# A change to a kernel

A Trainium2 kernel in raw Bass. Each change is traced through the code before it is run; then its result is given, and at the end why.

## The inputs

From the reference program:

~~~python
kernel_name = 'mk_gnn_resnorm_d4_gnn_r32_e9d445'
~~~

The reference program's inputs, by name, type and shape:

~~~text
x: float32 [50000, 128]
src: int32 [25000]
dst: int32 [25000]
edge_attr_64: float32 [25000, 64]
edge_weight: float32 [25000]
L0_gnn_W_fc: float32 [128, 128]
L0_gnn_w_attn: float32 [16]
L0_gnn_bias: float32 [128]
L1_gnn_W_src: float32 [128, 128]
L1_gnn_W_dst: float32 [128, 128]
L1_gnn_attn: float32 [8, 16]
L1_gnn_W_out: float32 [128, 128]
L1_gnn_b_out: float32 [128]
L1_gnn_gamma: float32 [128]
L1_gnn_beta: float32 [128]
L2_gnn_Ws: float32 [3, 128, 128]
L2_gnn_att_src: float32 [3, 128]
L2_gnn_att_dst: float32 [3, 128]
L2_gnn_bias: float32 [3, 128]
L3_gnn_W1: float32 [320, 256]
L3_gnn_b1: float32 [256]
L3_gnn_W2: float32 [256, 128]
L3_gnn_b2: float32 [128]
~~~

## The kernel

This version passes the check below. Parts that the changes do not touch are left out, as marked.

~~~python
import concourse.bass as bass
from concourse import mybir
from contextlib import ExitStack
fp32 = mybir.dt.float32
i32 = mybir.dt.int32
bf16 = mybir.dt.bfloat16
ALU = mybir.AluOpType
ACT = mybir.ActivationFunctionType
AX = mybir.AxisListType
P = 128
N_NODES = 50000
N_EDGES = 25000
D = 128
HEADS = 8
HD = D // HEADS
J = -(-N_EDGES // P)
SLOTS = P * J
ET = 4
EG = J // ET
NT = 8
NGRP = -(-N_NODES // (P * NT))
NPAD = NGRP * P * NT
TAIL = (N_NODES - (NGRP - 1) * P * NT) // NT
EXT = D + 2
ROWS = SLOTS + N_NODES
# ... lines 26 to 31 stand in the diff
    def __init__(self, eng, sem):
        self.base = sem.base if isinstance(sem, From) else 0
        self.sem = sem.sem if isinstance(sem, From) else sem
        self.eng, self.off, self.n = eng, self.base, 0
    def start(self, g, per, shift=0):
        self.off, self.n, self.per = g * per + (shift + self.base), 0, per
    def finish(self):
        assert self.n == self.per, (self.n, self.per)
    def inc(self, ins):
        self.n += 1
        ins.then_inc(self.sem, 1)
    def sync(self):
        hold(self.eng, self.sem, self.off + self.n)
    def fused(self):
        self.eng.wait_ge(self.sem, self.off + self.n)
    def link(self, ins):
        self.inc(ins)
        self.sync()
class From:
    def __init__(self, sem, base):
        self.sem, self.base = sem, base
def hold(eng, sem, value):
    if isinstance(sem, From):
        sem, value = sem.sem, value + sem.base
    eng.wait_ge(sem, value)
    if not isinstance(value, int):
        eng.nop(nofuse=True)
def load_store(load, store, eng):
    load(0, 0, 0, True)
    load(1, 1, 0, True)
    for g in range(2):
        store(g, g, 0, True)
        load(g + 2, g, 1, False)
    with eng.Fori(1, PAIRS - 1) as t:
        for b in range(2):
            store(t * 2 + b, b, t, False)
            load(t * 2 + b + 2, b, t + 1, False)
    store(EG - 3, 0, PAIRS - 1, False)
# ... lines 70 to 90 stand in the diff
    body(0, 0, 0, True)
    body(1, 1, 0, True)
    with eng.Fori(1, PAIRS) as t:
        body(t * 2, 0, t, False)
        body(t * 2 + 1, 1, t, False)
    body(EG - 1, 0, PAIRS, False)
def build(nc, x, src, dst, ew, ea, w0t, w_attn, bias0, w_src, w_dst, attn, w_out, b_out, gamma, beta,
          w2, a_src, a_dst, b2, w31, b31, w32, b32, out):
    ctx = ExitStack()
    with ctx:
        def sb(name, shape, dt=fp32):
            return ctx.enter_context(nc.sbuf_tensor(name, shape, dt))
        def sem(name):
            return ctx.enter_context(nc.semaphore(name))
        def two(name):
            return [sem(f"{name}{b}") for b in range(2)]
# ... lines 107 to 114 left out
        acc = dram("acc", (N_NODES + P, D))
# ... lines 116 to 125 left out
        cont = sb("cont", [P, J + 1])
# ... lines 127 to 139 left out
        gsrc = sb("gsrc", [P, J], i32)
# ... lines 141 to 146 left out
        cur2 = sb("cur2", [P, 2, ET], i32)
# ... lines 148 to 166 left out
        H = sb("H", [P, J, EXT])
        S = sb("S", [P, HEADS, J])
        F = sb("F", [P, HEADS, J])
        B = sb("B", [P, HEADS, J])
# ... lines 171 to 179 left out
        bufa = sb("bufa", [P, 2, NT, D])
        bufb = sb("bufb", [P, 2, NT, D])
        bufc = sb("bufc", [P, NT, D])
        bufd = sb("bufd", [P, NT, D])
# ... lines 184 to 187 left out
        w0a = bufd[:, 2, :]
# ... lines 189 to 191 left out
        srep = bufd[:, ET:2 * ET, :]
# ... lines 193 to 195 left out
        real = sb("real", [P, J])
        spare = sb("spare", [P, 1])
        spare_i = sb("spare_i", [P, 1], i32)
# ... lines 199 to 205 stand in the diff
        def dense_buf(n):
# ... lines 207 to 212 stand in the diff
        def bc(ap, n):
            return ap.unsqueeze(1).broadcast_to([P, n, D])
        def rows4(ap, g):
            return ap[0:SLOTS, :].rearrange("(p j) w -> p j w", p=P)[:, bass.ds(g * ET, ET), :]
        def node_rows(ap, g, off=0, parts=P):
            return ap[bass.ds(off + g * (P * NT), parts * NT), :].rearrange("(p r) w -> p r w", r=NT)
# ... lines 219 to 225 left out
        s_gmap = two("s_rows_looked_up")
        K6, K5 = range(6), range(5)
        s_ga = [two(f"s_gathered{k}_") for k in K6]
        s_idx = sem("s_indices_copied")
        at = [0]
        def idx(n):
            at[0] += n * EG
            return From(s_idx, at[0] - n * EG)
        gi0, s_scq, s_mapq, gi1, gi2, gi3, gi4, s_asq, gi5 = (idx(n) for n in (2, 2, 2, 2, 1, 1, 1, 1, 2))
# ... lines 235 to 238 left out
        s_he = [sem(f"s_h_kept{k}") for k in K5]
        s_sv = [sem(f"s_scored{k}") for k in (0, 1)]
        s_xst = two("s_x0dst_stored")
        s_sm = [sem(f"s_softmax{k}") for k in K5]
# ... lines 243 to 249 stand in the diff
        s_z = sem("s_slot_z")
        s_xo = [sem(f"s_slot_out{k}") for k in K5]
        s_sg = {k: sem(f"s_slot_sigmoid{k}") for k in (2, 3, 4)}
        s_ct = {k: sem(f"s_slot_turned{k}") for k in (1, 2, 3)}
# ... lines 254 to 256 left out
        s_wt, s_we, s_wm = sem("s_agg_turned"), sem("s_agg_T_kept"), sem("s_wout_product")
        s_rc = {k: sem(f"s_slot_rstd{k}") for k in (0, 1, 4)}
        s_rc2 = sem("s_slot_rstd_second")
        s_cs = [two(f"s_slots_stored{k}_") for k in K5]
        s_asc = two("s_acc_rows_scattered")
# ... lines 262 to 265 left out
        s_A = [sem(f"s_dense_A{n}") for n in range(5)]
        s_Bm = [sem(f"s_dense_B{m}") for m in range(3)]
        s_rd = [sem(f"s_dense_rstd{n}") for n in range(4)]
# ... lines 269 to 274 left out
        s_dx1 = two("s_x1_stored")
        s_dx3 = two("s_x3_stored")
        s_dt2 = [sem(f"s_t2_stored{m}") for m in range(3)]
        s_el = two("s_edge_attr_loaded")
        s_ma = sem("s_message_act")
        s_mp = sem("s_message_pe")
        s_mv = sem("s_message_dve")
        s_add = sem("s_messages_added")
        s_fl = two("s_final_loaded")
        s_fs = two("s_final_stored")
        s_fv = sem("s_final_dve")
        s_fv2 = sem("s_final_out")
        s_fr = sem("s_final_rstd")
# ... lines 288 to 294 stand in the diff
        DB = [1, 1, 2 + 2 * NT]
        mark = {}
        block = ctx.enter_context(nc.Block())
        N_LOADS = 26
        heads = [HEADS, HEADS, 1, 1, 1]
        @block.vector
        def _(dve):
            v = nc.vector
            c = Chain(dve, s_vset)
            for t, val in ((half, -0.5), (zero, 0.0), (one, 1.0)):
# ... lines 305 to 367 left out
            def spread(c, to, val, k_moved, sem_moved, name):
# ... lines 369 to 380 left out
            def stats(c, src_of, n, which, b):
                c.sync()
                for i in range(n):
                    c.inc(v.bn_stats(st[:, which, i, :], src_of(i)))
                c.sync()
                for i in range(n):
                    c.inc(v.bn_aggr(mvs[:, which, b, i, :], st[:, which, i, :]))
            def scale(c, src_of, dst_of, n, which, b):
                for i in range(n):
                    c.inc(v.tensor_scalar(dst_of(i), src_of(i), mvs[:, which, b, i, 0:1], rs[:, which, b, i:i + 1],
                                          ALU.subtract, ALU.mult))
            def softmax(k):
# ... lines 393 to 447 left out
                c.link(v.tensor_tensor(S[:, 0:nh, :], S[:, 0:nh, :], B[:, 0:nh, :], ALU.subtract))
                if k >= 2:
                    c.link(v.tensor_tensor(es[:], es[:], B[:, 0, :], ALU.subtract))
# ... lines 451 to 453 left out
                for h in hs:
                    c.inc(v.tensor_tensor_scan(F[:, h, :], cont[:, 0:J], S[:, h, :], 0.0, ALU.mult, ALU.add))
                c.sync()
                mark[f"sums{k}"] = c.n
# ... lines 458 to 485 stand in the diff
                c.link(v.tensor_copy(Cf[:, 0:D + nh], PS[0][:, 0:D + nh]))
                mark[f"cf{k}"] = c.n
# ... lines 488 to 498 left out
            def slot_update(k):
                def quad(t, b):
                    return t[:, b * ET:(b + 1) * ET, :]
                def aggregate(g, b, r, first):
                    c = Chain(dve, s_agg[k])
                    c.start(g, AGG[k])
                    hold(dve, s_cl[k][b], r * CLD[k] + CLD[k])
                    for i in range(ET):
                        hj = H[:, bass.ds(g * ET + i, 1), 0:D].rearrange("p a f -> p (a f)")
                        c.inc(v.scalar_tensor_tensor(hj, Cf[:, 0:D], firstm[:, bass.ds(g * ET + i, 1)], hj, ALU.mult, ALU.add))
                    c.sync()
                    if k >= 2:
                        for i in range(ET):
# ... lines 512 to 523 stand in the diff
                        c.inc(v.tensor_tensor(to, hg, B[:, 0, bass.ds(g * ET, ET)].unsqueeze(2).broadcast_to([P, ET, D]), ALU.mult))
                    else:
                        c.inc(v.tensor_tensor(to.rearrange("p j (h f) -> p j h f", f=HD),
                                              hg.rearrange("p j (h f) -> p j h f", f=HD),
                                              B[:, :, bass.ds(g * ET, ET)].rearrange("p h j -> p j h").unsqueeze(3).broadcast_to([P, ET, HEADS, HD]),
                                              ALU.mult))
                    if k == 0:
                        c.sync()
                        c.link(v.tensor_tensor(to, to, bufa[:, b, 0:ET, :], ALU.add))
                        c.inc(v.tensor_tensor(to, to, bc(bias_bc[:], ET), ALU.add))
                        stats(c, lambda i: bufc[:, b * ET + i, :], ET, 0, b)
# ... lines 535 to 582 left out
                def out2(g, b, r, first):
# ... lines 584 to 591 left out
                def y4(g, b, r, first):
# ... lines 593 to 598 left out
                    c.link(v.tensor_tensor(t, bufa[:, b, 0:ET, :], quad(bufd, b), ALU.add))
                    c.inc(v.tensor_tensor(t, t, bufa[:, b, ET:2 * ET, :], ALU.add))
                    stats(c, lambda i: bufb[:, b, ET + i, :], ET, 0, b)
                    c.finish()
                def out4(g, b, r, first):
                    c = Chain(dve, s_xo[4])
                    c.start(g, ET)
                    hold(dve, s_rc[4], g * 2 + 2)
                    hold(dve, s_y[4], g * (2 + 2 * ET) + 2 + 2 * ET)
                    stored_before(g, b, r, first)
                    scale(c, lambda i: bufb[:, b, ET + i, :], lambda i: bufb[:, b, i, :], ET, 0, b)
# ... lines 610 to 618 stand in the diff
                hold(dve, s_mm[0], g + 1)
                v.tensor_copy(S[:, :, bass.ds(g * ET, ET)].rearrange("p h j -> p j h"),
                              PS[6 + b][:, 0:ET * HEADS].rearrange("p (j h) -> p j h", h=HEADS)).then_inc(s_sv[0], 1)
            groups(dve, score0)
            scan_messages(0, softmax(0))
            slot_update(0)
            def dense_a1(g, b, r, first):
                c = Chain(dve, s_A[0])
                c.start(g, DA1)
                hold(dve, s_da_, g + 1)
                stats(c, lambda i: da[:, b, i, :], NT, 0, b)
# ... lines 630 to 667 left out
            def dense_b(m):
                def body(g, b, r, first):
                    c = Chain(dve, s_Bm[m])
                    c.start(g, DB[m])
                    hold(dve, s_dS[m], g * 3 + 3)
                    if m == 0:
                        hold(dve, s_A[3], g * DA4 + DA4)
                        if not first:
                            hold(dve, s_dN, g * NT - NT)
                    else:
                        hold(dve, s_Bm[m - 1], g * DB[m - 1] + DB[m - 1])
                    c.inc(v.tensor_tensor(dxm[:, b], dx2[:, b] if m == 0 else dxm[:, b], dsig[:, m], ALU.add))
                    if m == 2:
                        c.sync()
                        c.inc(v.tensor_tensor(dxm[:, b], dxm[:, b], dx2[:, b], ALU.add))
                        stats(c, lambda i: dxm[:, b, i, :], NT, 3, b)
                    c.finish()
# ... lines 685 to 703 left out
            def dedup(g, b, r, first):
# ... lines 705 to 720 left out
                c.link(v.tensor_tensor(cnt[:], cnt[:], real[:, bass.ds(g * ET, ET)], ALU.mult))
# ... lines 722 to 728 left out
                c.finish()
            groups(dve, dedup)
            dve.wait_ge(s_mv, EG * MV)
# ... lines 732 to 750 stand in the diff
            def move(to, of, sem_):
                a.activation(to, of, ACT.Copy).then_inc(sem_, 1)
            act.wait_ge(s_ld, 16 * N_LOADS)
            act.wait_ge(s_vset, 4)
            a.activation(lew[:], lew[:], ACT.Ln, bias=one[:, 0:1]).then_inc(s_aset, 1)
            def project(k):
                def body(g, b, r, first):
                    hold(act, s_tr[k], g + 1)
                    if not first:
                        hold(act, s_mm[k], g - 1)
                    move(bufT[:, b, 0:ET, :], PS[b][:, :].rearrange("p (j f) -> p j f", f=P), s_ev[k])
                    move(bufT[:, b, ET:2 * ET, :], PS[2 + b][:, :].rearrange("p (j f) -> p j f", f=P), s_ev[k])
                    hold(act, s_mm[k], g + 1)
                    move(H[:, bass.ds(g * ET, ET), 0:D], PS[4 + b][:, :].rearrange("p (j f) -> p j f", f=D), s_he[k])
                    if k == 1:
                        if not first:
                            hold(act, s_sv[1], g * 3 - 3)
                        a.activation(bufb[:, b, 0:ET, :], PS[6 + b][:, :].rearrange("p (j f) -> p j f", f=D),
                                     ACT.Copy, scale=0.2).then_inc(s_he[1], 1)
                groups(act, body)
            def exps(k):
                nh = heads[k]
                act.wait_ge(s_sm[k], mark[f"exp{k}"])
                a.activation(S[:, 0:nh, :], S[:, 0:nh, :], ACT.Exp).then_inc(s_exp, 1)
                if k >= 2:
                    a.activation(es[:], es[:], ACT.Exp).then_inc(s_exp, 1)
            def slot_update(k):
                if k == 0:
                    return
                def turn_agg(g, b, r, first):
                    hold(act, s_wt, g + 1)
                    if not first:
                        hold(act, s_wm, g)
                    move(bufT[:, 0, 0:ET, :], PS[0][:, :].rearrange("p (j f) -> p j f", f=P), s_we)
                def sigmoid(g, b, r, first):
# ... lines 786 to 793 stand in the diff
                        hold(act, s_cm[k], g)
                    move(bufT[:, 1, 0:ET, :], PS[1][:, :].rearrange("p (j f) -> p j f", f=P), s_ce[k])
                    hold(act, s_cm[k], g + 1)
# ... lines 797 to 802 left out
                    move(sdt[:, bass.ds(g * ET, 3), :], r3[:, :, D:EXT], s_cr[k])
                    move(sdt[:, bass.ds(g * ET + 3, 1), :], r4[:, :, D:EXT], s_cr[k])
# ... lines 805 to 808 left out
            def dense_m(m):
                banks = 5 if m == 0 else 2
                def body(g, b, r, first):
                    for q in range(2):
                        hold(act, s_dT[m], g * 2 + q + 1)
                        if q == 0 and not (isinstance(g, int) and g == 0):
                            hold(act, s_dM[m], g * 3)
                        move(dT[:, m, q * ET:(q + 1) * ET, :], PS[q][:, :].rearrange("p (j f) -> p j f", f=P), s_dE[m])
                    if not (isinstance(g, int) and g == 0):
                        hold(act, s_Bm[m], g * DB[m])
                        hold(act, s_dt2[m], g * 16)
                    for q, w in enumerate((3, 3, 2)):
                        hold(act, s_dM[m], g * 3 + q + 1)
                        a.activation(dsig[:, m, 3 * q:3 * q + w, :],
                                     PS[banks + q][:, 0:w * EXT].rearrange("p (j e) -> p j e", e=EXT)[:, :, 0:D],
                                     ACT.Sigmoid).then_inc(s_dS[m], 1)
                    for q, w in enumerate((3, 3, 2)):
                        move(trow[:, m, 3 * q:3 * q + w, :],
                             PS[banks + q][:, 0:w * EXT].rearrange("p (j e) -> p j e", e=EXT), s_dR[m])
                return body
            def dense_scale(g, b, r, first):
# ... lines 830 to 832 left out
                for i in range(NT):
                    a.activation(dx3[:, b, i, :], dxm[:, b, i, :], ACT.Identity, scale=rs[:, 3, b, i:i + 1],
                                 bias=nmr[:, b, i:i + 1]).then_inc(s_dN, 1)
            project(0)
            exps(0)
            act.wait_ge(s_agg[0], EG * AGG[0])
            skewed(act, [(dense_m(2), 3), (dense_m(0), 2), (dense_scale, 3), (dense_m(1), 2)])
            for q in range(2):
                act.wait_ge(s_cs[0][q], (PAIRS + 1 - q) * CST[0])
                act.wait_ge(s_dx1[q], (PAIRS + 1 - q) * 16)
                act.wait_ge(s_dx3[q], (PAIRS + 1 - q) * 32)
# ... lines 844 to 850 left out
            for k in (2, 3, 4):
                act.wait_ge(s_agg[k - 1], EG * AGG[k - 1])
# ... lines 853 to 858 left out
                for q in range(2):
                    act.wait_ge(s_cs[k - 1][q], (PAIRS + 1 - q) * CST[k - 1])
                slot_update(k)
            for q in range(2):
                act.wait_ge(s_cs[4][q], (PAIRS + 1 - q) * CST[4])
                act.wait_ge(s_asc[q], (PAIRS + 1 - q) * 64)
            def message(g, b, r, first):
# ... lines 866 to 870 left out
                for q in range(2):
                    a.activation(bufT[:, 1, q * ET:(q + 1) * ET, :], PS[4 + q][:, :].rearrange("p (j f) -> p j f", f=P),
                                 ACT.Relu, bias=b31c[:, q:q + 1]).then_inc(s_ma, 1)
                hold(act, s_mp, g * MP + 3)
                move(bufd[:, 0:ET, :], PS[6][:, :].rearrange("p (j f) -> p j f", f=D), s_ma)
                hold(act, s_mp, g * MP + 4)
                if not first:
# ... lines 878 to 883 stand in the diff
            def mm(to, w, m, start=True, stop=True):
                return t.matmul(to, w, m, start=start, stop=stop)
            pe.wait_ge(s_pset, 9)
            pe.wait_ge(s_vset, mark["rep"])
            t.transpose(PS[0][:, 0:P], bufc[:, 0, :], ident[:])
            t.transpose(PS[0][:, P:2 * P], bufc[:, 1, :], ident[:])
            for n in range(4):
                last = t.transpose(PS[1][0:8, n * P:(n + 1) * P], crep[:, n, :], ident[:])
            last.then_inc(s_eset, 1)
# ... lines 893 to 896 left out
            def project(k):
                def body(g, b, r, first):
                    hold(pe, s_ga[k][b], r * 128 + 128)
                    for i in range(ET):
                        t.transpose(PS[b][:, i * P:(i + 1) * P], bufa[:, b, i, :], ident[:])
                    for i in range(ET):
                        last = t.transpose(PS[2 + b][:, i * P:(i + 1) * P], bufa[:, b, ET + i, :], ident[:])
                    last.then_inc(s_tr[k], 1)
                    hold(pe, s_ev[k], g * 2 + 2)
                    if not first:
                        hold(pe, s_he[k], (g - 1) * (k + 1))
                        hold(pe, s_sv[k], g - 1 if k == 0 else g * 3 - 5)
                    for i in range(ET):
                        xs, xd = bufT[:, b, i, :], bufT[:, b, ET + i, :]
                        o = PS[4 + b][:, i * D:(i + 1) * D]
                        if k == 0:
                            e = PS[6 + b][:, i * HEADS:(i + 1) * HEADS]
                            mm(o, xs, w0[:, 0:D])
                            mm(e, xs, w0[:, D:D + HEADS], stop=False)
                            last = mm(e, xd, w0[:, D:D + HEADS], start=False)
                        else:
                            e = PS[6 + b][:, i * D:(i + 1) * D]
                            mm(o, xs, wsrc[:])
                            mm(e, xs, wsrc[:], stop=False)
                            last = mm(e, xd, wdst[:], start=False)
                    last.then_inc(s_mm[k], 1)
                groups(pe, body)
            def softmax(k):
                nh = heads[k]
# ... lines 926 to 928 left out
                for d in "fb":
                    pe.wait_ge(s_sm[k], mark[f"col{d}{k}"])
                    t.transpose(PS[0][0:nh, 0:P], colv[:, 0:nh], ident[:]).then_inc(s_moved, 1)
# ... lines 932 to 938 stand in the diff
                for i in range(n):
                    o = PS[to + i // 3][:, (i % 3) * EXT:(i % 3 + 1) * EXT]
                    mm(o, xT(i), wext[:, m, :], stop=False)
                    last = mm(o, ones3[:], b3[:, m, :], start=False)
                return last
            def slot_update(k):
                if k in (0, 4):
                    return
                def turn_agg(g, b, r, first):
                    hold(pe, s_agg[1], g * AGG[1] + AGG[1])
                    if not (isinstance(g, int) and g == 0):
                        hold(pe, s_we, g)
                    for i in range(ET):
                        last = t.transpose(PS[0][:, i * P:(i + 1) * P], bufc[:, b * ET + i, :], ident[:])
                    last.then_inc(s_wt, 1)
                def times_wout(g, b, r, first):
# ... lines 955 to 957 left out
                    for i in range(ET):
                        o = PS[2][:, i * D:(i + 1) * D]
                        mm(o, bufT[:, 0, i, :], wout[:], stop=False)
                        last = mm(o, ones3[:], b3[:, 3, 0:D], start=False)
                    last.then_inc(s_wm, 1)
                def turn_out(g, b, r, first):
# ... lines 964 to 966 left out
                    for i in range(ET):
                        last = t.transpose(PS[1][:, i * P:(i + 1) * P], bufb[:, b, i, :], ident[:])
                    last.then_inc(s_ct[k], 1)
# ... lines 970 to 978 left out
            def dense_m(m):
                banks = 5 if m == 0 else 2
                def body(g, b, r, first):
                    hold(pe, s_A[3] if m == 0 else s_Bm[m - 1], g * (DA4 if m == 0 else 1) + (DA4 if m == 0 else 1))
                    before = {0: (2, 1), 1: (0, 0), 2: (1, 0)}[m]
                    for q in range(2):
                        if m == 0:
                            if not (isinstance(g, int) and g == 0):
                                hold(pe, s_dE[2], g * 2 - 2 + q + 1)
                        elif m == 1:
                            hold(pe, s_dE[0], g * 2 + q + 1)
                        else:
                            if isinstance(g, int) and g == EG - 1:
                                hold(pe, s_dE[1], g * 2 + q + 1)
                            else:
                                hold(pe, s_dE[1], g * 2 + q + 1)
                        for i in range(ET):
                            xi = (dx2 if m == 0 else dxm)[:, b, q * ET + i, :]
                            last = t.transpose(PS[q][:, i * P:(i + 1) * P], xi, ident[:])
                        last.then_inc(s_dT[m], 1)
                    if m == 0:
                        if not (isinstance(g, int) and g == 0):
                            hold(pe, s_dR[0], g * 3)
                    elif m == 1:
                        if not (isinstance(g, int) and g == 0):
                            hold(pe, s_dR[2], g * 3)
                    else:
                        hold(pe, s_dR[1], g * 3 + 3)
                    for i in range(NT):
                        if i % ET == 0:
                            hold(pe, s_dE[m], g * 2 + i // ET + 1)
                        o = PS[banks + i // 3][:, (i % 3) * EXT:(i % 3 + 1) * EXT]
                        mm(o, dT[:, m, i, :], wext[:, m, :], stop=False)
                        last = mm(o, ones3[:], b3[:, m, :], start=False)
                        if i in (2, 5, 7):
                            last.then_inc(s_dM[m], 1)
# ... lines 1015 to 1030 left out
            def message(g, b, r, first):
# ... lines 1032 to 1034 left out
                for i in range(ET):
# ... lines 1036 to 1039 left out
                    last = t.transpose(PS[3][:, at], srep[:, i, :], ident[:])
                last.then_inc(s_mp, 1)
                hold(pe, s_ma, g * MA + 3)
                for q in range(2):
# ... lines 1044 to 1047 left out
                    last = mm(o, w31c[:, at], eaT, start=False)
                last.then_inc(s_mp, 1)
                hold(pe, s_ma, g * MA + 5)
                for i in range(ET):
# ... lines 1052 to 1054 left out
                    last = mm(o, ones3[:], b3[:, 4, 0:D], start=False)
                last.then_inc(s_mp, 1)
                hold(pe, s_ma, g * MA + 6)
                hold(pe, s_mv, g * MV + mark["same"])
                for i in range(ET):
                    last = mm(PS[7][:, i * D:(i + 1) * D], bufc[:, i, :], bufd[:, i, :])
                last.then_inc(s_mp, 1)
            groups(pe, message)
        @block.gpsimd
        def _(pool):
# ... lines 1065 to 1085 left out
            def fetch(table, idx, to, cur_, b, sem_):
# ... lines 1087 to 1090 left out
            def gather2(k, table, isrc, idst, free):
                def body(g, b, r, first):
                    c = Chain(pool, s_gi[k])
                    c.start(g, 2)
                    if not first:
                        hold(pool, s_ga[k][b], r * 128)
                        free(g, b, r)
                    c.inc(q.tensor_copy(cur[:, b, :], isrc[:, bass.ds(g * ET, ET)]))
                    c.inc(q.tensor_copy(cur2[:, b, :], idst[:, bass.ds(g * ET, ET)]))
                    c.sync()
                    fetch(table, None, lambda i: bufa[:, b, i, :], cur, b, s_ga[k][b])
                    fetch(table, None, lambda i: bufa[:, b, ET + i, :], cur2, b, s_ga[k][b])
# ... lines 1103 to 1108 left out
            for b in range(2):
                pool.wait_ge(s_ga[0][b], (PAIRS + 1 - b) * 128)
            def scatter_slots(g, b, r, first):
# ... lines 1112 to 1118 left out
                for i in range(ET):
                    q.indirect_dma_start(out=slot_of_node[:, :], out_offset=bass.IndirectOffsetOnAxis(ap=cur[:, b, i:i + 1], axis=0),
                                         in_=cur2[:, b, i:i + 1], in_offset=None, bounds_check=N_NODES - 1,
                                         oob_is_err=False).then_inc(s_scat[b], 16)
            groups(pool, scatter_slots)
            for b in range(2):
                pool.wait_ge(s_scat[b], (PAIRS + 1 - b) * 64)
            def look_up(g, b, r, first):
                c = Chain(pool, s_mapq)
                c.start(g, 2, -g if first else -2)
                if not first:
                    hold(pool, s_gmap[b], r * 64)
                    c.inc(q.tensor_copy(gsrc[:, bass.ds(g * ET - 2 * ET, ET)], cur2[:, b, :]))
# ... lines 1132 to 1155 stand in the diff
            def dense_a(g, b, r, first):
                hold(pool, s_dl[b], r * 16 + 16)
                if not first:
                    hold(pool, s_A[1], g * DA2 - DA2)
                q.tensor_tensor(da[:, b], dx[:, b], bc(bias_bc[:], NT), ALU.add).then_inc(s_da_, 1)
            def dense_t(g, b, r, first):
                hold(pool, s_A[1], g * DA2 + DA2)
                if not first:
                    hold(pool, s_A[2], g * DA3 - DA3)
                q.tensor_tensor(dt_[:, b], dx1[:, b], bc(bet_bc[:], NT), ALU.add).then_inc(s_dtt, 1)
# ... lines 1166 to 1172 stand in the diff
            stored(0)
            for b in range(2):
                pool.wait_ge(s_dx1[b], (PAIRS + 1 - b) * 16)
                pool.wait_ge(s_dx3[b], (PAIRS + 1 - b) * 32)
            for m in range(3):
                pool.wait_ge(s_dt2[m], EG * 16)
            groups(pool, gather2(1, t1[:, :], gsrc, gdst, lambda g, b, r: hold(pool, s_tr[1], g - 1)))
            for b in range(2):
                pool.wait_ge(s_ga[1][b], (PAIRS + 1 - b) * 128)
            skewed(pool, [(root(s_y[1], 1 + 2 * ET, s_rc[1], 0, ET), 0), (root(s_z, Z1, s_rc2, 1, ET), 0)])
            for k in (2, 3, 4):
# ... lines 1184 to 1193 left out
                for b in range(2):
                    pool.wait_ge(s_ga[k][b], (PAIRS + 1 - b) * 64)
# ... lines 1196 to 1209 left out
            skewed(pool, [(root(s_y[4], 2 + 2 * ET, s_rc[4], 0, ET), 0), (scatter_acc, 1)])
            for b in range(2):
                pool.wait_ge(s_asc[b], (PAIRS + 1 - b) * 64)
            stored(4)
            g2 = gather2(5, t3[:, :], gsrc, gdst, lambda g, b, r: hold(pool, s_mp, g * MP - 2 * MP + 1))
            def add(g, b, r, first):
                hold(pool, s_ma, g * MA + MA)
                hold(pool, s_mv, g * MV + mark["idx"])
                for i in range(ET):
                    q.indirect_dma_start(out=acc[:, :], out_offset=bass.IndirectOffsetOnAxis(ap=idx_add[:, b, i:i + 1], axis=0),
# ... lines 1220 to 1226 stand in the diff
            def load(to, of, slow=False):
                n_loads[0] += 1
                sp.dma_start(to, of, allow_slow_non_contiguous=slow).then_inc(s_ld, 16)
# ... lines 1230 to 1233 left out
            load(wa_bc[:], w_attn.unsqueeze(0).broadcast_to([P, HD]))
            load(bias_bc[:], bias0.unsqueeze(0).broadcast_to([P, D]))
# ... lines 1236 to 1258 left out
            sp.dma_start(acc[N_NODES:N_NODES + P, :], ident[:]).then_inc(s_accp, 16)
            def keep_dst(g, b, r, first):
                hold(sp, s_ga[0][b], r * 128 + 128)
                sp.dma_start(rows4(x0_dst, g), bufa[:, b, ET:2 * ET, :]).then_inc(s_xst[b], 16)
            groups(sp, keep_dst)
            def all_of(pair, per):
                for b in range(2):
                    sp.wait_ge(pair[b], (PAIRS + 1 - b) * per)
            def slots(k):
                def load_(g, b, r, first):
                    if not first:
                        hold(sp, *[(s_agg[0], (g - 1) * AGG[0]), (s_z, (g - 1) * Z1), (s_xo[2], g - 1), (s_xo[3], g - 1),
                                   (s_y[4], (g - 1) * (2 + 2 * ET))][k])
                    def get(to, of):
                        sp.dma_start(to, rows4(of, g)).then_inc(s_cl[k][b], 16)
                    get(bufa[:, b, 0:ET, :], [x0_dst, t1, x2s[0], x2s[1], x2s[2]][k])
                    if k >= 2:
                        get(gbuf[:, b, :, :], t2[k - 2])
                    if k == 4:
                        get(bufa[:, b, ET:2 * ET, :], x2s[0])
                def store(g, b, r, first):
                    hold(sp, s_xo[k], g * XO[k] + XO[k])
                    sp.dma_start(rows4([t1, x2s[0], x2s[1], x2s[2], t3][k], g), bufb[:, b, 0:ET, :]).then_inc(s_cs[k][b], 16)
                    if k in (1, 2, 3):
                        hold(sp, s_cr[k], g * 4 + 4)
                        sp.dma_start(rows4(t2[k - 1], g), trow[:, b, 0:ET, :]).then_inc(s_cs[k][b], 16)
                skewed(sp, [(load_, 0), (store, [2, 4, 3, 3, 3][k])])
# ... lines 1286 to 1289 left out
            sp.wait_ge(s_agg[0], EG * AGG[0])
            def dense_load(g, b, r, first):
                parts = TAIL if isinstance(g, int) and g == EG - 1 else P
                if not first:
                    hold(sp, s_da_, g - 1)
                sp.dma_start(dx[0:parts, b, :, :], node_rows(x, g, 0, parts)).then_inc(s_dl[b], 16)
            def parts_of(g):
                return TAIL if isinstance(g, int) and g == EG - 1 else P
            def store_x1(g, b, r, first):
                n = parts_of(g)
                hold(sp, s_A[1], g * DA2 + DA2)
                sp.dma_start(node_rows(t1, g, SLOTS, n), dx1[0:n, b, :, :]).then_inc(s_dx1[b], 16)
            def store_rows(m):
                def body(g, b, r, first):
                    n = parts_of(g)
                    hold(sp, s_dR[m], g * 3 + 3)
                    sp.dma_start(node_rows(t2[m], g, SLOTS, n), trow[0:n, m, :, :]).then_inc(s_dt2[m], 16)
                return body
            def store_x3(g, b, r, first):
                n = parts_of(g)
                hold(sp, s_dN, g * NT + NT)
                sp.dma_start(node_rows(t3, g, SLOTS, n), dx3[0:n, b, :, :]).then_inc(s_dx3[b], 16)
                sp.dma_start(node_rows(acc, g, 0, n), dx3[0:n, b, :, :]).then_inc(s_dx3[b], 16)
# ... lines 1313 to 1316 left out
            for k in (2, 3, 4):
                all_of(s_cs[k - 1], CST[k - 1])
# ... lines 1319 to 1321 left out
            def edge_attr(g, b, r, first):
                if not first:
                    hold(sp, s_mp, g * MP - 2 * MP + 1)
                sp.dma_start(eab[:, b, :, :], rows4(ea, g)).then_inc(s_el[b], 16)
            groups(sp, edge_attr)
# ... lines 1327 to 1341 stand in the diff
    import numpy as np
    import concourse.bacc as bacc
    from concourse.bass_utils import run_bass_kernel_spmd
    def slots(name, fill):
# ... lines 1346 to 1383 left out
~~~

## The check

Each version is built for the chip and then run in the instruction-level simulator with its race detector on. The run must end, and the outputs must be finite and agree with the reference within bounds. A version can fail by a data race, a semaphore race, a deadlock, NaN or inf, wrong values, a read of memory that it has not written, or a refusal by the build. The simulator fills memory that was never written with NaN and refuses most reads of bytes that still belong to an earlier tile.

## Change 1, to the kernel above

~~~diff
--- before.py
+++ after.py
@@ -26,6 +26,7 @@
 SKIP = 60000
 BIG = 1.0e38
 LN_EPS = 1e-5
+SCAN = HEADS + D
 assert EG == NGRP and EG % 2 == 1
 PAIRS = EG // 2
 class Chain:
@@ -70,21 +71,22 @@
     load(EG - 1, 0, PAIRS, False)
     store(EG - 2, 1, PAIRS - 1, False)
     store(EG - 1, 0, PAIRS, False)
-def skewed(eng, parts):
+def skewed(eng, parts, n=2):
     top = max(lag for _, lag in parts)
-    start = (top + 3) // 2 * 2
+    start = -(-(top + n) // n) * n
+    assert EG % n == 1
     def one(s):
         for part, lag in parts:
             g = s - lag
             if 0 <= g < EG:
-                part(g, g % 2, g // 2, g < 2)
+                part(g, g % n, g // n, g < n)
     for s in range(start):
         one(s)
-    with eng.Fori(start // 2, PAIRS) as t:
-        for q in range(2):
+    with eng.Fori(start // n, EG // n) as t:
+        for q in range(n):
             for part, lag in parts:
-                b = (q - lag) % 2
-                part(t * 2 + (q - lag), b, t + (q - lag - b) // 2, False)
+                b = (q - lag) % n
+                part(t * n + (q - lag), b, t + (q - lag - b) // n, False)
     for s in range(EG - 1, EG + top):
         one(s)
 def groups(eng, body):
@@ -199,7 +201,7 @@
         st = sb("st", [P, 4, NT, 6])
         mvs = sb("mvs", [P, 4, 2, NT, 2])
         rs = sb("rs", [P, 4, 2, NT])
-        nmr = sb("nmr", [P, 2, NT])
+        nmr = sb("nmr", [P, 4, NT])
         half = sb("half", [P, NT])
         Hflat = H[:, :, :].rearrange("p j e -> p (j e)")
         n_dense = [0]
@@ -207,6 +209,8 @@
             at = n_dense[0]
             n_dense[0] += n * NT * D
             return Hflat[:, at:at + n * NT * D].rearrange("p (b r f) -> p b r f", b=n, f=D)
+        fx, fy = (Hflat[:, n * 4 * NT * D:(n + 1) * 4 * NT * D].rearrange("p (b r f) -> p b r f", b=4, f=D)
+                  for n in range(2))
         dx, da, dx1, dy, dt_, dx2, dxm, dx3 = (dense_buf(n) for n in (2, 2, 2, 1, 2, 2, 2, 2))
         dsig, dT = dense_buf(3), dense_buf(3)
         PS = [ctx.enter_context(nc.psum_tensor(f"ps{i}", [P, 512], fp32)) for i in range(8)]
@@ -243,7 +247,7 @@
         s_moved, s_exp, s_scan = sem("s_softmax_moved"), sem("s_softmax_exp"), sem("s_scanned")
         s_smp = [From(s_moved, n) for n in (0, 5, 10, 16, 22)]
         s_sme = [From(s_exp, n) for n in (0, 1, 2, 4, 6)]
-        s_b = [From(s_scan, k * (EG * (ET + 1) - 1)) for k in K5]
+        s_b = [From(s_scan, k * SCAN) for k in K5]
         s_cl = [two(f"s_slots_loaded{k}_") for k in K5]
         s_agg = [sem(f"s_aggregated{k}") for k in K5]
         s_y = {k: sem(f"s_slot_y{k}") for k in (1, 4)}
@@ -288,7 +292,7 @@
         CLD = [16, 16, 32, 32, 48]
         CST = [16, 32, 32, 32, 16]
         MA, MP, MV = 7, 4, 13
-        AGG = [4 + 1 + 2 + 2 * ET, 5, 9, 9, 9]
+        AGG = [4 + 1 + 2 + 2 * ET, ET + 1, 2 * ET, 2 * ET, 2 * ET]
         XO = [ET, ET, 1, 1, ET]
         Z1 = 1 + ET + 2 + 2 * ET
         DA1, DA2, DA3, DA4 = 2 * NT, 1 + NT + 2 * NT, NT + 2 + 2 * NT, NT
@@ -458,28 +462,18 @@
                 return c
             def scan_messages(k, cs):
                 c = Chain(dve, s_b[k])
-                def body(g, first):
-                    c.start(g, ET + 1, 0 if first else -1)
-                    hg = H[:, bass.ds(g * ET, ET), 0:D]
-                    if heads[k] == 1:
-                        wv = S[:, 0, bass.ds(g * ET, ET)].unsqueeze(2).broadcast_to([P, ET, D])
-                        c.inc(v.tensor_tensor(hg, hg, wv, ALU.mult))
-                    else:
-                        hv = hg.rearrange("p j (h f) -> p j h f", f=HD)
-                        wv = S[:, :, bass.ds(g * ET, ET)].rearrange("p h j -> p j h").unsqueeze(3).broadcast_to(
-                            [P, ET, HEADS, HD])
-                        c.inc(v.tensor_tensor(hv, hv, wv, ALU.mult))
-                    for i in range(1 if first else 0, ET):
-                        c.fused()
-                        c.inc(v.scalar_tensor_tensor(H[:, bass.ds(g * ET + i, 1), 0:D], H[:, bass.ds(g * ET + i - 1, 1), 0:D],
-                                                     cont[:, bass.ds(g * ET + i, 1)], H[:, bass.ds(g * ET + i, 1), 0:D],
-                                                     ALU.mult, ALU.add))
                 if k < 2:
                     dve.wait_ge(s_he[k], EG * (k + 1))
-                body(0, True)
-                with dve.Fori(1, EG) as g:
-                    body(g, False)
-                hold(dve, s_b[k], EG * (ET + 1) - 1)
+                cols_of = [H[:, :, h * HD:(h + 1) * HD] for h in range(HEADS)]
+                for h, hv in enumerate(cols_of):
+                    w = S[:, h % heads[k], :].unsqueeze(2).broadcast_to([P, J, HD])
+                    c.inc(v.tensor_tensor(hv, hv, w, ALU.mult))
+                c.sync()
+                with dve.Fori(0, HD) as f8:
+                    for f in range(HEADS):
+                        hf = H[:, :, bass.ds(f8 * HEADS + f, 1)].rearrange("p j f -> p (j f)")
+                        v.tensor_tensor_scan(hf, cont[:, 0:J], hf, 0.0, ALU.mult, ALU.add).then_inc(s_scan, 1)
+                hold(dve, s_b[k], SCAN)
                 c = cs
                 nh = heads[k]
                 hold(dve, s_smp[k], (5 if k < 2 else 6))
@@ -512,12 +506,10 @@
                             hj = H[:, bass.ds(g * ET + i, 1), 0:D].rearrange("p a f -> p (a f)")
                             c.inc(v.scalar_tensor_tensor(hj, gbuf[:, b, i, 0:D], es[:, bass.ds(g * ET + i, 1)], hj,
                                                          ALU.mult, ALU.add))
-                        c.sync()
-                    if not first and k >= 1:
-                        if k == 1:
-                            hold(dve, s_wt, g - 1)
-                        else:
-                            hold(dve, s_sg[k], g - 1)
+                        c.finish()
+                        return
+                    if not first and k == 1:
+                        hold(dve, s_wt, g - 1)
                     hg = H[:, bass.ds(g * ET, ET), 0:D]
                     to = quad(bufc, b)
                     if heads[k] == 1:
@@ -610,9 +602,9 @@
                     c.finish()
                 skewed(dve, {0: [(aggregate, 0), (out0, 1)],
                              1: [(y1, 1), (out1, 2), (aggregate, 0), (z1, 1)],
-                             2: [(aggregate, 0), (out2, 1)],
-                             3: [(aggregate, 0), (out2, 1)],
-                             4: [(aggregate, 0), (out4, 2), (y4, 1)]}[k])
+                             2: [(out2, 1), (aggregate, 0)],
+                             3: [(out2, 1), (aggregate, 0)],
+                             4: [(y4, 1), (out4, 2), (aggregate, 0)]}[k])
                 dve.wait_ge(s_agg[k], EG * AGG[k])
                 dve.wait_ge(s_xo[k], EG * XO[k])
             def score0(g, b, r, first):
@@ -732,19 +724,10 @@
             def final_stats(g, b, r, first):
                 c = Chain(dve, s_fv)
                 c.start(g, 2 * NT)
-                hold(dve, s_fl[b], r * 16 + 16)
-                stats(c, lambda i: bufa[:, b, i, :], NT, 0, b)
+                hold(dve, s_fl[b % 2], r * 32 + 16 + b // 2 * 16)
+                stats(c, lambda i: fx[:, b, i, :], NT, b, 0)
                 c.finish()
-            def final_scale(g, b, r, first):
-                c = Chain(dve, s_fv2)
-                c.start(g, NT)
-                hold(dve, s_fr, g * 2 + 2)
-                hold(dve, s_fv, g * 2 * NT + 2 * NT)
-                if not first:
-                    hold(dve, s_fs[b], r * 16)
-                scale(c, lambda i: bufa[:, b, i, :], lambda i: bufb[:, b, i, :], NT, 0, b)
-                c.finish()
-            skewed(dve, [(final_stats, 0), (final_scale, 1)])
+            skewed(dve, [(final_stats, 0)], 4)
         @block.scalar
         def _(act):
             a = nc.scalar
@@ -786,8 +769,11 @@
                     hold(act, s_agg[k], g * AGG[k] + AGG[k])
                     if not first:
                         hold(act, s_y[4] if k == 4 else s_xo[k], (g - 1) * ((2 + 2 * ET) if k == 4 else 1))
-                    a.activation(bufd[:, b * ET:(b + 1) * ET, :], bufc[:, b * ET:(b + 1) * ET, :],
-                                 ACT.Sigmoid).then_inc(s_sg[k], 1)
+                    for i in range(ET):
+                        last = a.activation(bufd[:, b * ET + i, :],
+                                            H[:, bass.ds(g * ET + i, 1), 0:D].rearrange("p a f -> p (a f)"),
+                                            ACT.Sigmoid, scale=B[:, 0, bass.ds(g * ET + i, 1)])
+                    last.then_inc(s_sg[k], 1)
                 def keep_rows(g, b, r, first):
                     hold(act, s_ct[k], g + 1)
                     if not first:
@@ -878,6 +864,15 @@
                     hold(act, s_add, g * 64 - 64)
                 move(bufb[:, b, 0:ET, :], PS[7][:, :].rearrange("p (j f) -> p j f", f=D), s_ma)
             groups(act, message)
+            def final_scale(g, b, r, first):
+                hold(act, s_fr, g * 4 + 4)
+                if not first:
+                    hold(act, s_fs[b % 2], r * 32 - 16 + b // 2 * 16)
+                for i in range(NT):
+                    last = a.activation(fy[:, b, i, :], fx[:, b, i, :], ACT.Identity, scale=rs[:, b, 0, i:i + 1],
+                                        bias=nmr[:, b, i:i + 1])
+                last.then_inc(s_fv2, 1)
+            skewed(act, [(final_scale, 0)], 4)
         @block.tensor
         def _(pe):
             t = nc.tensor
@@ -932,7 +927,7 @@
                     pe.wait_ge(s_sm[k], mark[f"row{d}{k}"])
                     t.transpose(PS[1][:, 0:nh], rowc[0:nh, :], ident[0:nh, 0:nh]).then_inc(s_moved, 1)
                 pe.wait_ge(s_sm[k], mark[f"sums{k}"])
-                hold(pe, s_b[k], EG * (ET + 1) - 1)
+                hold(pe, s_b[k], SCAN)
                 mm(PS[0][:, 0:D], left[:], H[:, J - 1, 0:D])
                 mm(PS[0][:, D:D + nh], left[:], F[:, 0:nh, J - 1]).then_inc(s_moved, 1)
             def ext(m, to, xT, n):
@@ -1132,24 +1127,19 @@
                 c.inc(q.tensor_copy(cur[:, b, :], src_i[:, bass.ds(g * ET, ET)]))
                 c.sync()
                 fetch(slot_of_node[:, :], None, lambda i: cur2[:, b, i:i + 1], cur, b, s_gmap[b])
-            groups(pool, look_up)
-            for g in (EG - 2, EG - 1):
-                b = g % 2
-                pool.wait_ge(s_gmap[b], (PAIRS + 1 - b) * 64)
-                q.tensor_copy(gsrc[:, g * ET:(g + 1) * ET], cur2[:, b, :]).then_inc(s_idx, 1)
-            hold(pool, s_mapq, 2 * EG)
             def root(ready, count, out_sem, which, n, with_mean=False):
                 per = 4 if with_mean else 2
                 def body(g, b, r, first):
                     c = Chain(pool, out_sem)
                     c.start(g, per)
+                    w, u = (b, 0) if which is None else (which, b)
                     hold(pool, ready, g * count + count)
-                    c.link(q.tensor_scalar(rs[:, which, b, 0:n], mvs[:, which, b, 0:n, 1], LN_EPS, None, ALU.add))
-                    c.inc(q.tensor_tensor(rs[:, which, b, 0:n], rs[:, which, b, 0:n], half[:, 0:n], ALU.pow))
+                    c.link(q.tensor_scalar(rs[:, w, u, 0:n], mvs[:, w, u, 0:n, 1], LN_EPS, None, ALU.add))
+                    c.inc(q.tensor_tensor(rs[:, w, u, 0:n], rs[:, w, u, 0:n], half[:, 0:n], ALU.pow))
                     if with_mean:
-                        c.inc(q.tensor_scalar(nmr[:, b, 0:n], mvs[:, which, b, 0:n, 0], -1.0, None, ALU.mult))
+                        c.inc(q.tensor_scalar(nmr[:, b, 0:n], mvs[:, w, u, 0:n, 0], -1.0, None, ALU.mult))
                         c.sync()
-                        c.inc(q.tensor_tensor(nmr[:, b, 0:n], nmr[:, b, 0:n], rs[:, which, b, 0:n], ALU.mult))
+                        c.inc(q.tensor_tensor(nmr[:, b, 0:n], nmr[:, b, 0:n], rs[:, w, u, 0:n], ALU.mult))
                     c.finish()
                 return body
             groups(pool, root(s_agg[0], AGG[0], s_rc[0], 0, ET))
@@ -1166,7 +1156,12 @@
             pool.wait_ge(s_agg[0], EG * AGG[0])
             skewed(pool, [(root(s_A[1], DA2, s_rd[1], 1, NT), 2), (root(s_Bm[2], DB[2], s_rd[3], 3, NT, True), 4),
                           (dense_t, 2), (root(s_A[2], DA3, s_rd[2], 2, NT), 2),
-                          (root(s_A[0], DA1, s_rd[0], 0, NT), 1), (dense_a, 0)])
+                          (root(s_A[0], DA1, s_rd[0], 0, NT), 1), (dense_a, 0), (look_up, 0)])
+            for g in (EG - 2, EG - 1):
+                b = g % 2
+                pool.wait_ge(s_gmap[b], (PAIRS + 1 - b) * 64)
+                q.tensor_copy(gsrc[:, g * ET:(g + 1) * ET], cur2[:, b, :]).then_inc(s_idx, 1)
+            hold(pool, s_mapq, 2 * EG)
             def stored(k):
                 for b in range(2):
                     pool.wait_ge(s_cs[k][b], (PAIRS + 1 - b) * CST[k])
@@ -1220,7 +1215,7 @@
                                          in_=bufb[:, b, i, :], in_offset=None, compute_op=ALU.add).then_inc(s_add, 16)
                     hold(pool, s_add, g * 64 + i * 16 + 16)
             load_store(g2, add, pool)
-            groups(pool, root(s_fv, 2 * NT, s_fr, 0, NT))
+            skewed(pool, [(root(s_fv, 2 * NT, s_fr, None, NT, True), 0)], 4)
         @block.sync
         def _(sp):
             n_loads = [0]
@@ -1327,15 +1322,15 @@
             sp.wait_ge(s_add, EG * 64)
             sp.wait_ge(s_mp, EG * MP)
             def final_load(g, b, r, first):
-                parts = TAIL if isinstance(g, int) and g == EG - 1 else P
+                n = parts_of(g)
                 if not first:
-                    hold(sp, s_fv2, g * NT - NT)
-                sp.dma_start(bufa[0:parts, b, :, :], node_rows(acc, g, 0, parts)).then_inc(s_fl[b], 16)
+                    hold(sp, s_fv2, g - 3)
+                sp.dma_start(fx[0:n, b, :, :], node_rows(acc, g, 0, n)).then_inc(s_fl[b % 2], 16)
             def final_store(g, b, r, first):
-                parts = TAIL if isinstance(g, int) and g == EG - 1 else P
-                hold(sp, s_fv2, g * NT + NT)
-                sp.dma_start(node_rows(out, g, 0, parts), bufb[0:parts, b, :, :]).then_inc(s_fs[b], 16)
-            load_store(final_load, final_store, sp)
+                n = parts_of(g)
+                hold(sp, s_fv2, g + 1)
+                sp.dma_start(node_rows(out, g, 0, n), fy[0:n, b, :, :]).then_inc(s_fs[b % 2], 16)
+            skewed(sp, [(final_load, 0), (final_store, 2)], 4)
             all_of(s_fs, 16)
             all_of(s_el, 16)
 def kernel(**inputs):
~~~

### Trace

**Step 1. Hunks in order, with constants.** J=196, EG=49, PAIRS=24, TAIL=106, D=128, HEADS=8, HD=16, EXT=130.
- `SCAN = 136`.
- `skewed` gains a depth `n`.
- `nmr` becomes [P,4,NT]; `fx` and `fy` are four-deep views of `Hflat`.
- `s_b[k]` base becomes k*136; AGG for k>=2 becomes 8.
- `scan_messages`: 8 wide multiplies, then 128 column scans of H.
- `aggregate` for k>=2 ends after the gbuf adds, with no bufc write and no `s_sg` wait.
- DVE part order changes for k=2, 3, 4.
- `final_stats` reads fx; the final scale moves to ACT (`s_fv2`, one increment per group).
- `sigmoid` reads H with scale=B.
- PE waits for SCAN.
- `look_up` and its tail move into the Pool dense phase; `root` gains `which=None`.
- SP final load and store use fx/fy, `s_fl[b % 2]` and `s_fs[b % 2]`.

**Step 2. Does `skewed` still cover every group?** For n=2, top=1 and top=2 give start 4, as before. The loop still ends at 24. For n=4, 49%4=1. With top=0, start is 4 and the loop runs t=1..11, so s=4..47, then s=48. With top=2, start is 8, t=2..11 covers s=8..47, then s=48..50 follow. At s=8 with lag 2: b=(0-2)%4=2, r=t+(-2-2)//4=1, g=6, and 6=4*1+2. Coverage is exact, and group 48 stays a Python int for TAIL.

**Step 3. Are the scan counts and values right?** The multiplies increment 8 times, and `c.sync()` waits for base+8 before any scan reads H. The loop adds 16*8=128, so 136 in all, which matches both `hold(..., SCAN)` calls. Columns `f8 * HEADS + f` run 0..127. State is cont[j]*state + H[j] from 0.0, the old recurrence. For k<2, slice h uses `S[:, h, :]`; otherwise head 0. The columns are independent. The (j f) merge has f of size 1 and stride 130 on j, which is expressible as a single step.

**Step 4. Does `aggregate` match AGG?** For k>=2 there are 4 increments, a sync, 4 more and `finish`: 8. For k=1 it is 4+1=5. For k=0 it is still 15. The removed `s_sg` wait protected bufc, which this path no longer writes. The bufc write for k=1 keeps `hold(dve, s_wt, g - 1)`.

**Step 5. Can the new ACT reads of H and B collide?** `hold(act, s_agg[k], g * AGG[k] + AGG[k])` orders the H writes first. Reuse of bufd waits for out2 or y4 of g-2. At the next k, DVE first passes `dve.wait_ge(s_xo[k], EG * XO[k])`, whose groups consume the sigmoid output. B is a [P,1] SBUF scale, which ScalarE takes. The increment sits on the last of four ACTIVATEs. The Trainium skill gives ScalarE as a strict FIFO, which favours this, although it spells out completion order only for matmuls.

**Step 6. Can the new DVE order deadlock?** For k=2 at step s, out2(s-1) needs sigmoid(s-1), which needs aggregate(s-1) from the previous step. Load s needs out2(s-2). For k=4, y4(s-1) needs sigmoid(s-1); out4(s-2) needs root(s-2), fed by y4(s-2) one step earlier. The store of s-3 needs out4(s-3), also earlier. The ACT lag of `keep_rows`, the body of `stored_before` and the head of y4 are left out. The printed lines show no cycle.

**Step 7. Does the moved `look_up` keep its counts?** Groups 0 and 1 give one increment each at offsets 0 and 1. Groups 2..48 give 94. The tail copies give 2, so the total is 98=2*EG. `s_gmap[b]` is awaited at r*64 before slot reuse. The tail still precedes gather2(1), which needs gsrc. Closed by `hold(pool, s_mapq, 2 * EG)`.

**Step 8. Space and lifetime of fx and fy.** Each takes 4*8*128=4096 floats; together they end at 8192, within H's 25480. SP first waits for `s_add` and `s_mp` in full. nmr grows by 64 bytes.

**Step 9. Final arithmetic and slot reuse.** Statistics give 16 increments, matching `s_fv`. Root with mean gives 4, matching `g * 4 + 4`. nmr=-mean*rs, so Identity gives (x-mean)*rs. Load g waits for `s_fv2` >= g-3, so scale g-4 has finished with fx, rs and nmr. DVE reaches mvs only after load g. Counts agree, provided the load wait identifies its load.

**Step 10. Which increments can meet the load wait?** The load is `.then_inc(s_fl[b % 2], 16)`; the wait is `r * 32 + 16 + b // 2 * 16`. For g=0 it is `s_fl[0]` >= 16; for g=2 it is 32. SP issues load 0 at s=0, load 1 at s=1 and load 2 at s=2. `if not first` skips the guard for g<4, and store 0 comes only after load 2. Loads 0 and 2 can therefore both be in flight on `s_fl[0]`. In mid-run, load 10 needs `s_fv2` >= 7, meaning scale 6, and says nothing about load 8. The overlap is permanent.

**Step 11. Does queue order separate them?** Both go out from SP. The Trainium skill's DMA page says completion is not FIFO per issuing engine, and that two DMAs in flight on one semaphore let the earlier wait pass on the later one's engine completions. Here the 16 awaited for group 0 may include some of load 2's increments, so DVE may read `fx[:, 0]` before it has landed. The removed `load_store` form issued load 2 only after store 0's wait on `s_fv2`, with one semaphore per slot. Nothing in the new lines replaces that order.

**Step 12. Is the store side alike?** Scale g waits for `r * 32 - 16 + b // 2 * 16`. For g=4 that is `s_fs[0]` >= 16, meaning store 0. Store 2 needs only `s_fv2` >= 3, true before scale 4 issues, so stores 0 and 2 can both be raising `s_fs[0]`. The same ambiguity guards fy. The endings through `all_of` await full totals and are sound.

**Step 13. Weighing.** The scan, AGG, sigmoid and look-up work closes on printed counts. The final pass has four buffers but only two DMA semaphores per direction, with intermediate waits that two unordered DMAs can meet. The first such wait is DVE's on `s_fl[0]` for group 0. A semaphore race is the expected report; a pass remains possible if the detector treats one queue's DMAs as ordered.

Verdict before the run: it fails with a semaphore race (chance of passing: 32 in 100).

### Result

The version failed with a semaphore race.

~~~text
SemaphoreRace: DVE (I-4510) waits for semaphore $249 s_final_loaded0 >= 16, which can be met by SP (I-11975) (incremented it to 16) and also by SP (I-11977) (incremented it to 32): on hardware the wait may pass after either.
~~~

## Trying a fix

Step 10 found it: DVE's wait on $249 s_final_loaded0 >= 16 is load 0's, and SP I-11977, raising it to 32, is load 2. Step 12 shows the store twin. Each of four slots needs its own semaphore; with $249 near the 256 limit, finished s_dx1 and s_dx3 serve slots 2 and 3.

~~~diff
--- before.py
+++ after.py
@@ -285,6 +285,6 @@
         s_mv = sem("s_message_dve")
         s_add = sem("s_messages_added")
-        s_fl = two("s_final_loaded")
-        s_fs = two("s_final_stored")
+        s_fl = [From(s, 0) for s in two("s_final_loaded")] + [From(s_dx1[b], (PAIRS + 1 - b) * 16) for b in range(2)]
+        s_fs = [From(s, 0) for s in two("s_final_stored")] + [From(s_dx3[b], (PAIRS + 1 - b) * 32) for b in range(2)]
         s_fv = sem("s_final_dve")
         s_fv2 = sem("s_final_out")
@@ -725,5 +725,5 @@
                 c = Chain(dve, s_fv)
                 c.start(g, 2 * NT)
-                hold(dve, s_fl[b % 2], r * 32 + 16 + b // 2 * 16)
+                hold(dve, s_fl[b], r * 16 + 16)
                 stats(c, lambda i: fx[:, b, i, :], NT, b, 0)
                 c.finish()
@@ -868,5 +868,5 @@
                 hold(act, s_fr, g * 4 + 4)
                 if not first:
-                    hold(act, s_fs[b % 2], r * 32 - 16 + b // 2 * 16)
+                    hold(act, s_fs[b], r * 16)
                 for i in range(NT):
                     last = a.activation(fy[:, b, i, :], fx[:, b, i, :], ACT.Identity, scale=rs[:, b, 0, i:i + 1],
@@ -1326,11 +1326,12 @@
                 if not first:
                     hold(sp, s_fv2, g - 3)
-                sp.dma_start(fx[0:n, b, :, :], node_rows(acc, g, 0, n)).then_inc(s_fl[b % 2], 16)
+                sp.dma_start(fx[0:n, b, :, :], node_rows(acc, g, 0, n)).then_inc(s_fl[b].sem, 16)
             def final_store(g, b, r, first):
                 n = parts_of(g)
                 hold(sp, s_fv2, g + 1)
-                sp.dma_start(node_rows(out, g, 0, n), fy[0:n, b, :, :]).then_inc(s_fs[b % 2], 16)
+                sp.dma_start(node_rows(out, g, 0, n), fy[0:n, b, :, :]).then_inc(s_fs[b].sem, 16)
             skewed(sp, [(final_load, 0), (final_store, 2)], 4)
-            all_of(s_fs, 16)
+            for b in range(4):
+                hold(sp, s_fs[b], (EG // 4 + (b < EG % 4)) * 16)
             all_of(s_el, 16)
 def kernel(**inputs):
~~~

Load g now follows scale g-4, which followed DVE's wait for load g-4 on the same semaphore; store g follows scale g, which awaited store g-4. Bases are 400 and 384 for s_dx1, 800 and 768 for s_dx3, all reached before the final pass. Slot 0 ends at 13 transfers, the others at 12. Left-out uses of the borrowed semaphores, or a hidden race behind the single ACT increments, remain risks; a pass is likelier than not. Chance of passing: 80 in 100.

The patched version passed the check.

The pass confirms that the four-slot rotation with one semaphore per slot and direction satisfies the check; the patched version was not run on a chip. The patch cures the fault and gives up none of the overlap. The load and store hunks were tested only together. That left-out lines use `s_dx1` and `s_dx3` harmlessly was partly a guess, which the pass bears out. A semaphore per slot is not the only cure for the loads: with two semaphores kept, a guard of `s_fv2` >= g-1 before load g, for g >= 2, would order it after DVE's wait for load g-2, with less overlap. That was not tried.

## Why change 1 failed

The deciding rule is from the Trainium skill's DMA page: a DMA's engines finish independently, so two DMAs in flight must not share a semaphore on which a wait counts only one of them. Before the change, load 2 waited through store 0 for `s_fv2` >= 8, that is for group 0's scale, which had followed load 0. By that page a chip would be harmed too: DVE could read `fx[:, 0]` before it has fully landed (not run).

The trace in hindsight. The forecast was right. Steps 10 and 11 decided it, and both hold. Step 12's second fault, store 2 issued at `s_fv2` >= 3 while scale 4 waits for `s_fs[0]` >= 16, follows from the code but was not reported; the patched version removes it with a semaphore per slot. Step 6 rested partly on left-out lines; the patched version leaves those parts as they were and passes. The closing doubt, whether one queue's DMAs count as ordered for the detector, is settled for this pair: they do not.

To carry over. When a buffer rotation is deepened, count the DMAs that can be in flight on each completion semaphore. A wait that counts only some of them needs a semaphore per slot, or a guard that issues the uncounted DMAs only after that wait, or after the DMAs it counts have completed. A wait that counts all of them is sound.
